# A change to a kernel

A Trainium2 kernel in Tile for eight cores. Each change is traced through the code before it is run; then its result is given, and at the end why.

## The reference

~~~python
import numpy as np
import jax
import jax.numpy as jnp
def _softmax(x, axis=-1):
    return jax.nn.softmax(x, axis=axis)
def _gelu(x):
    return jax.nn.gelu(x, approximate=True)
def _silu(x):
    return jax.nn.silu(x)
def _sigmoid(x):
    return jax.nn.sigmoid(x)
def _layernorm(x, axis=-1, eps=1e-05):
    m = jnp.mean(x, axis=axis, keepdims=True)
    v = jnp.var(x, axis=axis, keepdims=True)
    return (x - m) / jnp.sqrt(v + eps)
def _scatter_add(tgt, idx, src, axis=0):
    return tgt.at[idx].add(src)
def _segment_sum(src, seg, n):
    return jax.ops.segment_sum(src, seg, n)
kernel_name = 'mk_xattn_seq_d1_seqx_r4_0fcf36'
def setup_float32(seed: int=0):
    np.random.seed(seed)
    _w = jnp.asarray
    def _rec_inputs():
        import jax
        import jax.numpy as jnp
        _rk = jax.random.key(0)
        x = -0.0002928 + 1 * jax.random.normal(jax.random.fold_in(_rk, 1), (16, 256, 512), jnp.float32)
        _lenS = 256 - jax.random.randint(jax.random.fold_in(_rk, 7), (16,), 0, max(1, 256 // 4) + 1, jnp.int32)
        _lenS2 = 256 - jax.random.randint(jax.random.fold_in(_rk, 8), (16,), 0, max(1, 256 // 4) + 1, jnp.int32)
        _ctx_2048P = jax.random.normal(jax.random.fold_in(_rk, 11), (16, 16, 512), jnp.float32)
        _ctx_2048c = jax.random.dirichlet(jax.random.fold_in(_rk, 511), 0.3 * jnp.ones((16,), jnp.float32), (16, 256))
        _ctx_2048t = jnp.einsum('bsk,bkd->bsd', _ctx_2048c, _ctx_2048P)
        _ctx_2048t = _ctx_2048t * jax.lax.rsqrt(jnp.mean(jnp.square(_ctx_2048t)) + 1e-12) * 0.953939
        ctx_2048 = -1.39393e-06 + 0.999914 * (_ctx_2048t + 0.3 * jax.random.normal(jax.random.fold_in(_rk, 611), (16, 256, 512), jnp.float32))
        return (x, ctx_2048)
    x, ctx_2048 = _rec_inputs()
    def _L0_xattn_setup():
        import math
        import jax, jax.numpy as jnp
        import numpy as np
        C = 256
        H = 16
        DH = C // H
        EPS = 1e-05
        def pos_enc(c, T, dtype):
            pos = jnp.arange(T, dtype=jnp.float32)[:, None]
            div = jnp.exp(jnp.arange(0, c, 2, dtype=jnp.float32) * (-math.log(10000.0) / c))
            ang = pos * div
            pe = jnp.zeros((T, c), dtype=jnp.float32)
            pe = pe.at[:, 0::2].set(jnp.sin(ang)).at[:, 1::2].set(jnp.cos(ang))
            return pe.T.astype(dtype)
        def layer_norm(x, g, b):
            mu = jnp.mean(x, axis=-1, keepdims=True)
            var = jnp.mean(jnp.square(x - mu), axis=-1, keepdims=True)
            return (x - mu) * jax.lax.rsqrt(var + EPS) * g + b
        key = jax.random.key(0)
        ks = jax.random.split(key, 16)
        s = 1.0 / math.sqrt(C)
        inp = {'zt_prev': jax.random.normal(ks[0], (2, C, 512), jnp.float32), 'za': jax.random.normal(ks[1], (2, C, 512), jnp.float32), 'Wq': jax.random.normal(ks[2], (C, C), jnp.float32) * s, 'Wk': jax.random.normal(ks[3], (C, C), jnp.float32) * s, 'Wv': jax.random.normal(ks[4], (C, C), jnp.float32) * s, 'Wo': jax.random.normal(ks[5], (C, C), jnp.float32) * s, 'ln_q_g': jnp.ones((C,), jnp.float32), 'ln_q_b': jnp.zeros((C,), jnp.float32), 'ln_kv_g': jnp.ones((C,), jnp.float32), 'ln_kv_b': jnp.zeros((C,), jnp.float32), 'ffn_ln_g': jnp.ones((C,), jnp.float32), 'ffn_ln_b': jnp.zeros((C,), jnp.float32), 'W1': jax.random.normal(ks[6], (C, 2 * C), jnp.float32) * s, 'b1': jnp.zeros((2 * C,), jnp.float32), 'W2': jax.random.normal(ks[7], (2 * C, C), jnp.float32) * (1.0 / math.sqrt(2 * C)), 'b2': jnp.zeros((C,), jnp.float32)}
        return inp
    _L0_xattn_all = _L0_xattn_setup()
    _L0_xattn_in = {k: v for k, v in _L0_xattn_all.items() if k in ('Wq', 'Wk', 'Wv', 'Wo', 'ln_q_g', 'ln_q_b', 'ln_kv_g', 'ln_kv_b', 'ffn_ln_g', 'ffn_ln_b', 'W1', 'b1', 'W2', 'b2')}
    del _L0_xattn_all
    return {'x': x, 'ctx_2048': ctx_2048, 'L0_xattn_Wq': _L0_xattn_in['Wq'], 'L0_xattn_Wk': _L0_xattn_in['Wk'], 'L0_xattn_Wv': _L0_xattn_in['Wv'], 'L0_xattn_Wo': _L0_xattn_in['Wo'], 'L0_xattn_ln_q_g': _L0_xattn_in['ln_q_g'], 'L0_xattn_ln_q_b': _L0_xattn_in['ln_q_b'], 'L0_xattn_ln_kv_g': _L0_xattn_in['ln_kv_g'], 'L0_xattn_ln_kv_b': _L0_xattn_in['ln_kv_b'], 'L0_xattn_ffn_ln_g': _L0_xattn_in['ffn_ln_g'], 'L0_xattn_ffn_ln_b': _L0_xattn_in['ffn_ln_b'], 'L0_xattn_W1': _L0_xattn_in['W1'], 'L0_xattn_b1': _L0_xattn_in['b1'], 'L0_xattn_W2': _L0_xattn_in['W2'], 'L0_xattn_b2': _L0_xattn_in['b2']}
def reference_float32(x, ctx_2048, L0_xattn_Wq, L0_xattn_Wk, L0_xattn_Wv, L0_xattn_Wo, L0_xattn_ln_q_g, L0_xattn_ln_q_b, L0_xattn_ln_kv_g, L0_xattn_ln_kv_b, L0_xattn_ffn_ln_g, L0_xattn_ffn_ln_b, L0_xattn_W1, L0_xattn_b1, L0_xattn_W2, L0_xattn_b2):
    import jax
    import jax.numpy as jnp
    def _L0_xattn_ref(zt_prev, za, Wq, Wk, Wv, Wo, ln_q_g, ln_q_b, ln_kv_g, ln_kv_b, ffn_ln_g, ffn_ln_b, W1, b1, W2, b2):
        import math
        import jax, jax.numpy as jnp
        import numpy as np
        C = 256
        H = 16
        DH = C // H
        EPS = 1e-05
        def pos_enc(c, T, dtype):
            pos = jnp.arange(T, dtype=jnp.float32)[:, None]
            div = jnp.exp(jnp.arange(0, c, 2, dtype=jnp.float32) * (-math.log(10000.0) / c))
            ang = pos * div
            pe = jnp.zeros((T, c), dtype=jnp.float32)
            pe = pe.at[:, 0::2].set(jnp.sin(ang)).at[:, 1::2].set(jnp.cos(ang))
            return pe.T.astype(dtype)
        def layer_norm(x, g, b):
            mu = jnp.mean(x, axis=-1, keepdims=True)
            var = jnp.mean(jnp.square(x - mu), axis=-1, keepdims=True)
            return (x - mu) * jax.lax.rsqrt(var + EPS) * g + b
        B, _, Tq = zt_prev.shape
        Tk = za.shape[-1]
        q = jnp.transpose(zt_prev + pos_enc(C, Tq, zt_prev.dtype)[None], (0, 2, 1))
        kv = jnp.transpose(za + pos_enc(C, Tk, za.dtype)[None], (0, 2, 1))
        q = layer_norm(q, ln_q_g, ln_q_b)
        kv = layer_norm(kv, ln_kv_g, ln_kv_b)
        def split(x):
            Bt, T, _ = x.shape
            return jnp.transpose(x.reshape(Bt, T, H, DH), (0, 2, 1, 3))
        Q = split(q @ Wq)
        K = split(kv @ Wk)
        V = split(kv @ Wv)
        attn = jnp.einsum('bhqd,bhkd->bhqk', Q, K) / math.sqrt(DH)
        ctx = jnp.einsum('bhqk,bhkd->bhqd', jax.nn.softmax(attn, axis=-1), V)
        ctx = jnp.transpose(ctx, (0, 2, 1, 3)).reshape(B, Tq, C)
        y = ctx @ Wo
        r = y + q
        h = layer_norm(r, ffn_ln_g, ffn_ln_b)
        h = jax.nn.gelu(h @ W1 + b1, approximate=False) @ W2 + b2
        out = h + r
        return jnp.transpose(out, (0, 2, 1))
    x = _L0_xattn_ref(x, ctx_2048, L0_xattn_Wq, L0_xattn_Wk, L0_xattn_Wv, L0_xattn_Wo, L0_xattn_ln_q_g, L0_xattn_ln_q_b, L0_xattn_ln_kv_g, L0_xattn_ln_kv_b, L0_xattn_ffn_ln_g, L0_xattn_ffn_ln_b, L0_xattn_W1, L0_xattn_b1, L0_xattn_W2, L0_xattn_b2)
    return x
_drawn_inputs = setup_float32
def setup_float32(seed=0):
    import zlib
    import numpy as np
    out = dict(_drawn_inputs(seed))
    spreads = {'L0_xattn_ln_q_g': (1.0, 0.2),
     'L0_xattn_ln_q_b': (0.0, 0.1),
     'L0_xattn_ln_kv_g': (1.0, 0.2),
     'L0_xattn_ln_kv_b': (0.0, 0.1),
     'L0_xattn_ffn_ln_g': (1.0, 0.2),
     'L0_xattn_ffn_ln_b': (0.0, 0.1),
     'L0_xattn_b1': (0.0, 0.1),
     'L0_xattn_b2': (0.0, 0.1)}
    factors = {}
    for name, (base, spread) in spreads.items():
        noise = np.random.default_rng([zlib.crc32(name.encode()), seed]).standard_normal(out[name].shape)
        drawn = base * np.exp(spread * noise) if base else spread * noise
        out[name] = jnp.asarray(drawn.astype(out[name].dtype))
    for name, factor in factors.items():
        out[name] = (out[name] * factor).astype(out[name].dtype)
    return out
def setup_inputs():
    return {k: jnp.asarray(v).astype(jnp.bfloat16) for k, v in setup_float32(0).items()}
def reference(**inputs):
    out = reference_float32(**{k: v.astype(jnp.float32) for k, v in inputs.items()})
    return jax.tree.map(lambda v: v.astype(jnp.bfloat16), out)
~~~

## The kernel

This version passes the check below. Parts that the changes do not touch are left out, as marked.

~~~python
import math
import numpy as np
import ml_dtypes
import concourse.bass as bass
import concourse.tile as tile
from concourse import mybir
from concourse.libnrt import get_dma_mask_from_physical, logical_to_physical_core_id
BF = mybir.dt.bfloat16
F32 = mybir.dt.float32
I32 = mybir.dt.int32
ALU = mybir.AluOpType
ACT = mybir.ActivationFunctionType
AX = mybir.AxisListType
ET = mybir.EngineType
C, T, H, DH, NB = 256, 512, 16, 16, 2
EPS = 1e-5
SAFE_QK2 = 57600.0
SPEC = 8
def input_shard_spec():
    ax = ("core_a", "core_b", "hbm")
    return {"x": (ax, None, None), "ctx_2048": (ax, None, None)}
def _consts():
# ... lines 23 to 34 left out
    small = np.concatenate([ident, mean, ones, blk], axis=1)
    return pe.astype(ml_dtypes.bfloat16), small.astype(ml_dtypes.bfloat16), np.concatenate([blk, ident[:, 64:68], ident[:, 0:4]], axis=1).astype(np.float32)
def kernel(tc: tile.TileContext, ins: dict, outs: list) -> None:
    nc = tc.nc
    W = {k.replace("L0_xattn_", ""): v for k, v in ins.items()}
# ... lines 40 to 44 left out
    with ExitStack() as es:
        pool = lambda name, bufs, **k: es.enter_context(tc.tile_pool(name=name, bufs=bufs, **k))
        cst = pool("cst", 1)
        wk = pool("wk", 2)
        pp = pool("pp", 10)
        psS = pool("psS", 3, space=bass.MemoryType.PSUM)
        psV = pool("psV", 1, space=bass.MemoryType.PSUM)
        psM = pool("psM", 1, space=bass.MemoryType.PSUM)
        pieces = [(0, 0, T), (1, 0, 256), (1, 256, 128), (1, 384, 128)]
        land = [cst.tile([128, 8, 2 * n], BF, name=f"land{i}") for i, (_, _, n) in enumerate(pieces)]
        cc = es.enter_context(
            tc.collective(replica_groups=[list(range(8))], shared_outs=[l[:] for l in land], sems=4)
        )
        es.enter_context(tc.manual_schedule(engines={ET.Activation, ET.DVE, ET.PE, ET.Pool}))
        mm = nc.tensor.matmul
        V, G, A = nc.vector, nc.gpsimd, nc.scalar
        xr = [cst.tile([128, 2, T], BF, name=f"xr{b}") for b in range(NB)]
        cr = [cst.tile([128, 2, T], BF, name=f"cr{b}") for b in range(NB)]
        pe = cst.tile([128, 2, T], BF, name="pe")
        small = cst.tile([128, 392], BF, name="small")
        mask = cst.tile([128, 16], F32, name="mask")
        wqkv = cst.tile([128, 2, 3, C], BF, name="wqkv")
# ... lines 67 to 69 left out
        def ldv(eng, n):
            k = 4 if n == "b1" else 2
            vec[n] = cst.tile([128, k], BF, name="v_" + n)
            eng.dma_start(out=vec[n][:], in_=W[n].rearrange("(k p) -> p k", p=128))
        for k in range(2):
            nc.sync.dma_start(out=xr[0][:, k], in_=view(x_d, 0)[:, k])
            A.dma_start(out=pe[:, k], in_=pe_d[:, k * T : k * T + T])
        nc.sync.dma_start(out=small[:], in_=small_d[:])
        nc.sync.dma_start(out=cr[0][:], in_=view(c_d, 0))
        A.preload_act_table_set("natural_log_exp_and_others")
        ldw(nc.sync, 0, "Wq")
        ldw(nc.sync, 1, "Wk")
        for n in ("ln_q_g", "ln_kv_g", "ln_q_b"):
            ldv(G, n)
        G.dma_start(out=mask[:], in_=mask_d[:])
        ldw(nc.sync, 2, "Wv")
        nc.sync.dma_start(out=cr[1][:], in_=view(c_d, 1))
        nc.sync.dma_start(out=xr[1][:], in_=view(x_d, 1))
        wo = cst.tile([128, 2, C], BF, name="wo")
        w1 = cst.tile([128, 2, 2 * C], BF, name="w1")
        w2 = cst.tile([128, 4, C], BF, name="w2")
        ident, meanm, ones, blk = (small[:, 0:128], small[:, 128:256], small[:, 256:384], small[:, 384:392])
        QM = [cst.tile([128, H, T], BF, name=f"QM{b}") for b in range(NB)]
        KA = [[cst.tile([128, T], BF, name=f"KA{b}{e}") for e in range(2)] for b in range(NB)]
        KB = [[cst.tile([128, T], BF, name=f"KB{b}{e}") for e in range(2)] for b in range(NB)]
        VA = [cst.tile([128, 4, H, 17], BF, name=f"VA{b}") for b in range(NB)]
        neghalf = cst.tile([128, 4], F32, name="neghalf")
        zero = cst.tile([128, T], BF, name="zero")
# ... lines 98 to 102 left out
        for e in range(2):
            V.memset(KB[0][e][0:64, :], 1.0)
        zb = lambda n: zero[:].unsqueeze(1).to_broadcast([128, n, T])
        nc.sync.dma_start(out=QM[0][:, 8:16, :], in_=zb(8))
        def misc(shape, dt=F32, big=False):
            if big:
                return psS.tile(shape, dt, name="S")
            return psM.tile(shape, dt, name="M")
        wc = cst.tile([128, 2, 3, C], BF, name="wc")
        w1c = cst.tile([128, 2, 2 * C], BF, name="w1c")
        bq = cst.tile([128, 2], F32, name="bq")
        b1f = cst.tile([128, 4], F32, name="b1f")
        b2f = cst.tile([128, 2], F32, name="b2f")
        gf = cst.tile([128, 2], F32, name="gf")
        bqf = cst.tile([128, 2], F32, name="bqf")
        bvc = cst.tile([128, 2], BF, name="bvc")
        gkf = cst.tile([128, 2], F32, name="gkf")
        def matvec(ps, w, v, n):
            for m in range(n):
                for k in range(2):
                    mm(ps[:, m : m + 1], w[:, k, m * 128 : m * 128 + 128], v[:, k : k + 1], start=k == 0, stop=k == 1)
        def prep_w1():
            wg = wk.tile([128, 2, 2 * C], BF, name="qraw", bufs=1)
            for k in range(2):
                V.tensor_scalar(wg[:, k, :], w1[:, k], vec["ffn_ln_g"][:, k : k + 1], None, ALU.mult)
            yield
            ps = misc([128, T])
            for k in range(2):
                mm(ps[:], meanm, wg[:, k, :], start=k == 0, stop=k == 1)
            for k in range(2):
                V.tensor_tensor(w1c[:, k], wg[:, k, :], ps[:], ALU.subtract)
            yield
        def prep_bias():
            ps = misc([128, 8])
            matvec(ps[:, 0:2], wqkv[:, :, 2, :], vec["ln_kv_b"], 2)
            matvec(ps[:, 2:6], w1, vec["ffn_ln_b"], 4)
            V.tensor_copy(bvc[:], ps[:, 0:2])
            V.tensor_tensor(b1f[:], ps[:, 2:6], vec["b1"][:], ALU.add)
            V.tensor_copy(b2f[:], vec["b2"][:])
            yield
            ps = misc([128, 2])
            matvec(ps, wo, bvc, 2)
            V.tensor_tensor(bqf[:], ps[:], vec["ln_q_b"][:], ALU.add)
            yield
        def stat_mm(ps, xp, sq, n):
            for i, src in enumerate((xp, sq)):
                for t in range(n // 128):
                    for k in range(2):
                        mm(ps[:, i, t : t + 1], src[:, k, t * 128 : t * 128 + 128], meanm[:, 0:1], start=k == 0, stop=k == 1)
        def rstd_steps(ps, n, res, act=False):
            nt = n // 128
            st = wk.tile([128, 2, 4], F32, name="st", bufs=4)
            rs = wk.tile([128, 4], F32, name="rs", bufs=4)
# ... lines 156 to 158 left out
            nm2 = wk.tile([128, 4], F32, name="nm2")
            V.scalar_tensor_tensor(nm2[:, :nt], st[:, 0, :nt], -1.0, st[:, 0, :nt], ALU.mult, ALU.mult)
            yield
            ve = wk.tile([128, 4], F32, name="ve")
            V.scalar_tensor_tensor(ve[:, :nt], st[:, 1, :nt], EPS, nm2[:, :nt], ALU.add, ALU.add)
            if act:
                ln = wk.tile([128, 4], F32, name="ln")
# ... lines 166 to 170 left out
        def rstd(ps, n):
            res = []
            for _ in rstd_steps(ps, n, res):
                pass
            return res
        def diag(col, n):
            dg = wk.tile([128, T], BF, name="dg")
            for t in range(n // 128):
                V.tensor_scalar(dg[:, t * 128 : t * 128 + 128], ident, col[:, t : t + 1], None, ALU.mult)
            return dg
        def proj(ps, i, e, src):
            for k in range(2):
                mm(ps, wc[:, k, i, e * 128 : e * 128 + 128], src[:, k, :], start=k == 0, stop=k == 1)
        rq = [cst.tile([128, 2, T], BF, name=f"rq{b}") for b in range(NB)]
        bcs = [cst.tile([128, 3, T], BF, name=f"bcs{b}") for b in range(NB)]
        qcs = [cst.tile([128, 2, T], BF, name=f"qc{b}") for b in range(NB)]
        cp = [cst.tile([128, 2, T], BF, name=f"cp{b}") for b in range(NB)]
        xp = [cst.tile([128, 2, T], BF, name=f"xp{b}") for b in range(NB)]
        flag = [cst.tile([1, 1], I32, name=f"flag{b}") for b in range(NB)]
        st_x, rs_x, rs_c = {}, {}, {}
        def k_done(b, e):
            G.tensor_copy(KB[b][e][64:128, :], KA[b][e][64:128, :])
        def q_mask(b, e, qt, j, E=V):
            E.tensor_scalar(QM[b][:, 8 * e + j, :], qt, bq[:, e : e + 1], mask[:, j : j + 1], ALU.add, ALU.mult)
        def q_done(b, e, qt, js):
            V.tensor_scalar(qcs[b][:, e, :], qt, bq[:, e : e + 1], None, ALU.add)
            for j in js:
                nc.sync.dma_start(out=QM[b][16 * j : 16 * j + 16, 8 * e + j, :], in_=qcs[b][16 * j : 16 * j + 16, e, :])
        def job_k(b, e):
            ps = misc([128, T])
            proj(ps[:], 1, e, cp[b])
            V.tensor_tensor(KA[b][e][:], ps[:], bcs[b][:, 0, :], ALU.mult)
            k_done(b, e)
        def job_q(b, e):
            ps = misc([128, T])
            proj(ps[:], 0, e, xp[b])
            qt = wk.tile([128, T], BF, name="qt")
            V.tensor_tensor(qt[:], ps[:], bcs[b][:, 1, :], ALU.mult)
            q_done(b, e, qt[:], range(8))
        def job_v(b, tt):
            ps = misc([128, 2, C]) if b or tt else psV.tile([128, 2, C], F32, name="pv")
            for t in range(2):
                kt = tt * 2 + t
                for k in range(2):
                    mm(ps[:, t, :], cp[b][:, k, kt * 128 : kt * 128 + 128], wc[:, k, 2, :], start=k == 0, stop=k == 1)
            for t in range(2):
                kt = tt * 2 + t
                V.tensor_scalar(
                    VA[b][:, kt, :, 0:16], ps[:, t, :].rearrange("p (h d) -> p h d", h=H), rs_c[b][:, kt : kt + 1], None, ALU.mult
                )
        def job_bc(b, i, col):
            dg = diag(col, T)
            yield
            ps = misc([128, T])
            mm(ps[:], ones, dg[:], start=True, stop=True)
            V.tensor_copy(bcs[b][:, i, :], ps[:])
            yield
        def job_mr(b):
            mr = wk.tile([128, 4], F32, name="mr")
            V.tensor_tensor(mr[:], st_x[b][:, 0, :], rs_x[b][:], ALU.mult)
            yield from job_bc(b, 2, mr)
        def job_res(b):
            for k in range(2):
                G.tensor_tensor(rq[b][:, k, :], xp[b][:, k, :], bcs[b][:, 1, :], ALU.mult)
                G.tensor_tensor(rq[b][:, k, :], rq[b][:, k, :], bcs[b][:, 2, :], ALU.subtract)
            yield
            yield
            yield
            yield
            yield
            for k in range(2):
                V.tensor_scalar(rq[b][:, k, :], rq[b][:, k, :], gf[:, k : k + 1], bqf[:, k : k + 1], ALU.mult, ALU.add)
            yield
        sqq = {}
        def job_sq(b):
            sqq[b] = wk.tile([128, 2, 2, T], BF, name="sqq", bufs=1)
            for e in range(2):
                (V if b + e else G).tensor_tensor(sqq[b][:, 1, e], KA[b][e][:], KA[b][e][:], ALU.mult)
            V.tensor_tensor(sqq[b][:, 0], qcs[b][:], qcs[b][:], ALU.mult)
        def job_check(b):
# ... lines 251 to 255 left out
            mx = wk.tile([128, 2], BF, name="mx")
# ... lines 257 to 261 left out
            m2 = wk.tile([1, 2], F32, name="m2")
            V.tensor_reduce(m2[:], ps[:], AX.X, ALU.max)
            pr = wk.tile([1, 1], F32, name="pr")
# ... lines 265 to 267 left out
        sq = [wk.tile([128, 2, T], BF, name="sq") for _ in range(2)]
        wg = wk.tile([128, 2, 3, C], BF, name="wg0", bufs=1)
        pa = psS.tile([128, 2, T], F32, name="S")
        pb = psS.tile([128, 2, T], F32, name="S")
        pc = psS.tile([128, 2, T], F32, name="S")
        qraw = wk.tile([128, 2, T], BF, name="qraw", bufs=1)
        kraw = wk.tile([128, 2, T], BF, name="kraw", bufs=1)
        def wgain(i, k, g, E):
            E.tensor_scalar(wg[:, k, i, :], wqkv[:, k, i, :], g[:, k : k + 1], None, ALU.mult)
        def wcentre(i, ps, part, ks=(0, 1)):
            for k in ks:
                if part == 0:
                    mm(ps, meanm, wg[:, k, i, :], start=k == 0, stop=k == 1)
                else:
                    V.tensor_tensor(wc[:, k, i, :], wg[:, k, i, :], ps, ALU.subtract)
        pw = psV.tile([128, T], F32, name="pv")
        def warm(n):
            for _ in range(n):
                mm(pw[:], zero[:, 0:128], zero[:], start=True, stop=True)
        def diag2(dg, col, on):
            for t, E in on:
                o = dg[:, t * 128 : t * 128 + 128]
                if E is A:
                    A.activation(o, ident, ACT.Copy, scale=col[:, t : t + 1])
                else:
                    E.tensor_scalar(o, ident, col[:, t : t + 1], None, ALU.mult)
        def warm2(n):
            for _ in range(n):
                mm(pc[:, 1, :], zero[:, 0:128], zero[:], start=True, stop=True)
# ... lines 297 to 304 left out
        stx = psM.tile([128, 2, 4], F32, name="M")
# ... lines 306 to 319 left out
        dgx = wk.tile([128, T], BF, name="dg")
        diag2(dgx, rs_x[0], ((0, G), (1, G), (2, A), (3, A)))
        wcentre(0, pa[:, 0, 0:C], 0)
        stc = psV.tile([128, 2, 4], F32, name="pv")
        stat_mm(stc, cp[0], sq[1], T)
        wcentre(1, pb[:, 0, 0:C], 0)
        psb = psM.tile([128, 2], F32, name="M")
# ... lines 327 to 339 left out
        dgc = wk.tile([128, T], BF, name="dg")
# ... lines 341 to 345 left out
        pk1 = psM.tile([128, T], F32, name="M")
        proj(pk1[:], 1, 1, cp[0])
        pq1 = psV.tile([128, T], F32, name="pv")
        proj(pq1[:], 0, 1, xp[0])
        qt0 = wk.tile([128, T], BF, name="qt")
# ... lines 351 to 363 left out
        def ksel(b, h):
            return (KA if h % 8 < 4 else KB)[b][h // 8]
        def fill(b):
            for e in range(2):
                V.memset(KA[b][e][64:96, :], 1.0)
            for g in range(4):
                row = 64 if g % 2 == 0 else 0
                mt = wk.tile([128, 4, 128], BF, name="mt", bufs=1)
                V.memset(mt[:], 0.0)
                for t in range(4):
                    for j in range(4):
                        ps = psM.tile([128, T], F32, name="M")
                        mm(ps[:], QM[b][:, 4 * g + j, t * 128 : t * 128 + 128], ksel(b, 4 * g)[:], start=True, stop=True)
                        V.tensor_reduce(mt[:, t, row + j : row + j + 1], ps[:], AX.X, ALU.max, negate=True)
                ps = psM.tile([128, T], F32, name="M")
                for t in range(4):
                    mm(ps[:, t * 128 : t * 128 + 128], mt[:, t], ident, start=True, stop=True)
                for j in range(4):
                    col = 8 + 4 * (g % 2) + j
                    V.scalar_tensor_tensor(QM[b][:, 4 * g + j, :], ps[:], mask[:, col : col + 1], QM[b][:, 4 * g + j, :],
                                           ALU.mult, ALU.add)
        def guard(b, engines):
            val = nc.values_load(flag[b][0:1, 0:1], engines=engines, min_val=0, max_val=1,
                                 skip_runtime_bounds_check_because="a comparison writes 0 or 1")
            return tc.If(val != 0)
        ctx = [cst.tile([128, n // 128, C], BF, name=f"ctx{i}") for i, (_, _, n) in enumerate(pieces)]
        class Unit:
            def __init__(self, piece, pair, kk):
                self.b, self.q0, self.nq = pieces[piece]
                self.piece, self.pair, self.kk = piece, pair, kk
                self.kpb = T // self.nq if self.nq in (128, 256) else 1
                self.ctx = ctx[piece]
            def first(self):
                return self.pair % 2 == 0 and self.kk == 0
            def tiles(self):
                for jj in range(2):
                    for m in range(self.kpb):
                        yield jj, 2 * self.pair + jj, self.kk * self.kpb + m, m * self.nq
            def qk(self, S=None):
                self.S = S if S is not None else psS.tile([128, 2, T], F32, name="S")
                for jj, h, kt, o in self.tiles():
                    mm(self.S[:, jj, o : o + self.nq], ksel(self.b, h)[:, kt * 128 : kt * 128 + 128],
                       QM[self.b][:, h, self.q0 : self.q0 + self.nq], start=True, stop=True)
            def ex(self, again=False):
                n = self.nq * self.kpb
                if not again:
                    self.P = pp.tile([128, 2, T], BF, name="P")
                A.activation(self.P[:, :, :n], self.S[:, :, :n], ACT.Exp, scale=0.25)
            def pvm(self, state):
                ntq = self.nq // 128
                g = self.pair // 2
                first = self.first()
                if first:
                    state["pv"] = psV.tile([128, ntq, 4, 17], F32, name="pv")
                pv = state["pv"]
                for jj, h, kt, o in self.tiles():
                    for t in range(ntq):
                        mm(pv[:, t, h % 4, :], self.P[:, jj, o + t * 128 : o + t * 128 + 128], VA[self.b][:, kt, h, :],
                           start=first, stop=kt == 3, skip_group_check=True)
                        first = False
                if self.pair % 2 == 1 and self.kk == 4 // self.kpb - 1:
                    rc = wk.tile([128, 4, 4], F32, name="rc")
                    V.reciprocal(rc[:, :ntq], pv[:, :, :, 16])
                    V.tensor_tensor(
                        self.ctx[:, :, 64 * g : 64 * g + 64].rearrange("p t (j d) -> p t j d", j=4),
                        pv[:, :, :, 0:16],
                        rc[:, :ntq].unsqueeze(3).to_broadcast([128, ntq, 4, 16]),
                        ALU.mult,
                    )
        def units(piece):
            nq = pieces[piece][2]
            kpb = T // nq if nq in (128, 256) else 1
            return [Unit(piece, p, kk) for p in range(8) for kk in range(4 // kpb)]
        ob = [cst.tile([128, 2, n], BF, name=f"ob{i}") for i, (_, _, n) in enumerate(pieces)]
        hs = [cst.tile([128, 4, n], BF, name=f"hs{i}") for i, (_, _, n) in enumerate(pieces)]
        hp = [cst.tile([128, 4, n], F32, name=f"hp{i}") for i, (_, _, n) in enumerate(pieces[:1])]
        rr = [cst.tile([128, 2, n], BF, name=f"rr{i}") for i, (_, _, n) in enumerate(pieces)]
        cT = [cst.tile([128, 2, n], BF, name=f"cT{i}") for i, (_, _, n) in enumerate(pieces)]
        rz = [cst.tile([128, 2, n], BF, name=f"rz{i}") for i, (_, _, n) in enumerate(pieces)]
        rsr = {}
        def p_tr(i, ks=(0, 1), big=False):
            ntq = pieces[i][2] // 128
            tp = misc([128, 2, T], BF, big=big)
            for k in ks:
                for t in range(ntq):
                    nc.tensor.transpose(tp[:, k, t * 128 : t * 128 + 128], ctx[i][:, t, k * 128 : k * 128 + 128], ident)
            n = pieces[i][2]
            V.tensor_copy(cT[i][:, ks[0] : ks[-1] + 1, :], tp[:, ks[0] : ks[-1] + 1, :n])
        def p_wo(i, ms):
            b, q0, n = pieces[i]
            ps = misc([128, len(ms), n])
            for a, m in enumerate(ms):
                for k in range(2):
                    mm(ps[:, a, :], wo[:, k, m * 128 : m * 128 + 128], cT[i][:, k, :], start=k == 0, stop=k == 1)
            sl = slice(ms[0], ms[-1] + 1)
            V.tensor_tensor(rr[i][:, sl, :], ps[:], rq[b][:, sl, q0 : q0 + n], ALU.add)
        def p_sq(i):
            sq = wk.tile([128, 2, T], BF, name="sq")
            V.tensor_tensor(sq[:, :, : pieces[i][2]], rr[i][:], rr[i][:], ALU.mult)
            return sq
        def p_stat(i, sq):
            n = pieces[i][2]
            ps = misc([128, 2, 4])
            stat_mm(ps, rr[i], sq, n)
            rsr[i] = rstd(ps, n)[1]
        def p_bc(i):
            n = pieces[i][2]
            dg = diag(rsr[i], n)
            yield
            ps = misc([128, T])
            mm(ps[:, :n], ones, dg[:, :n], start=True, stop=True)
            bc = wk.tile([128, T], BF, name="bcr")
            V.tensor_copy(bc[:, :n], ps[:, :n])
            for k in range(2):
                V.tensor_tensor(rz[i][:, k, :], rr[i][:, k, :], bc[:, :n], ALU.mult)
            yield
        def hp1():
            hp.append(wk.tile([128, 4, pieces[1][2]], F32, name="sqq", bufs=1))
        def w1_mm(ps, i, m):
            for k in range(2):
                mm(ps, w1c[:, k, m * 128 : m * 128 + 128], rz[i][:, k, :], start=k == 0, stop=k == 1)
        def p_w1(i, ms):
            n = pieces[i][2]
            ps = misc([128, len(ms), n])
            for a, m in enumerate(ms):
                w1_mm(ps[:, a, :], i, m)
            for a, m in enumerate(ms):
                V.tensor_scalar(hp[i][:, m, :], ps[:, a, :], b1f[:, m : m + 1], None, ALU.add)
        def gelu(i):
            A.activation(hs[i][:], hp[i][:], ACT.Gelu)
        def p_w2(i, ms, big=False):
            n = pieces[i][2]
            ps = misc([128, len(ms), n], big=big)
            for a, m in enumerate(ms):
                for k in range(4):
                    mm(ps[:, a, :], w2[:, k, m * 128 : m * 128 + 128], hs[i][:, k, :], start=k == 0, stop=k == 3)
            for a, m in enumerate(ms):
                V.scalar_tensor_tensor(ob[i][:, m, :], ps[:, a, :], b2f[:, m : m + 1], rr[i][:, m, :], ALU.add, ALU.add)
        def send(i):
            b, q0, n = pieces[i]
            dst = lambda k: out_d[:, k * 128 : k * 128 + 128, q0 : q0 + n].rearrange("(r b) p t -> b p r t", b=2)[b]
            for arm in tc.SwitchCoreId([ET.Pool, ET.SP], n=128):
                rank = arm.logical % 8
                to = logical_to_physical_core_id(arm.logical - rank, arm.node_id_4)
                me = int(arm) % 128
                if rank:
                    cc.remote_dma(
                        land[i][:, rank, :], ob[i][:].rearrange("p k t -> p (k t)"), remote_sem=cc.sems[i],
                        pid=to % 8, routing_id=arm.pa.rid, dma_engine_mask=get_dma_mask_from_physical(me, to),
                    )
                else:
                    cc.wait_entry_barrier(synchronizes=[land[i][:]])
                    tot = 0
                    for r in range(1, 8):
                        src = logical_to_physical_core_id(arm.logical + r, arm.node_id_4)
                        tot += bin(get_dma_mask_from_physical(src, to)).count("1")
                    cc.wait_inc(cc.sems[i], tot, acquire=[land[i][:]])
                    for k in range(2):
                        nc.sync.dma_start(out=dst(k)[:, 0], in_=ob[i][:, k, :])
                        nc.sync.dma_start(out=dst(k)[:, 1:8], in_=land[i][:, 1:8, k * n : k * n + n])
        U = units(0) + units(1) + units(2) + units(3)
        n0, n1, n2 = 32, 48, 56
        at = {}
        def put(u, f):
            at.setdefault(u, []).append(f)
        def spread(us, make):
            box = []
            def go():
                if not box:
                    box.append(make())
                next(box[0])
            for u in us:
                put(u, go)
        def v0():
            psv = psV.tile([128, C], F32, name="pv")
            wcentre(2, psv[:], 0)
            wcentre(2, psv[:], 1)
        sqs = {}
        chk0 = job_check(0)
        def sq1(src, key):
            sqs[key] = wk.tile([128, 2, T], BF, name="sq")
            G.tensor_tensor(sqs[key][:], src[:], src[:], ALU.mult)
        def stat1(src, key):
            ps = misc([128, 2, 4])
            stat_mm(ps, src, sqs[key], T)
            return rstd(ps, T)
        def stat1c():
            rs_c[1] = stat1(cp[1], "c")[1]
        def stat1x():
            st_x[1], rs_x[1] = stat1(xp[1], "x")
        def x1():
            V.tensor_tensor(xp[1][:], xr[1][:], pe[:], ALU.add)
            sqs["x"] = wk.tile([128, 2, T], BF, name="sq")
            V.tensor_tensor(sqs["x"][:], xp[1][:], xp[1][:], ALU.mult)
        def k01():
            qt = wk.tile([128, T], BF, name="qt")
            V.tensor_tensor(qt[:], qraw[:, 1, :], pc[:, 0, :], ALU.mult)
            q_done(0, 0, qt0[:], range(4, 8))
            q_done(0, 1, qt[:], range(8))
            nc.sync.dma_start(out=QM[1][:], in_=zb(16))
            nc.sync.dma_start(out=wo[:], in_=W["Wo"].rearrange("(k p) c -> p k c", p=128))
            nc.sync.dma_start(out=w1[:], in_=W["W1"].rearrange("(k p) c -> p k c", p=128))
            nc.sync.dma_start(out=w2[:], in_=W["W2"].rearrange("(k p) c -> p k c", p=128))
            job_sq(0)
            for e in range(2):
                k_done(0, e)
            G.tensor_tensor(cp[1][:], cr[1][:], pe[:], ALU.add)
            sq1(cp[1], "c")
            for n in ("ln_kv_b", "ffn_ln_g", "ffn_ln_b", "b1", "b2"):
                ldv(G, n)
        def ones1():
            for e in range(2):
                G.memset(KB[1][e][0:64, :], 1.0)
# ... lines 577 to 585 left out
        put(10, stat1x)
        spread((11, 12), lambda: job_bc(1, 0, rs_c[1]))
        spread((13, 14), lambda: job_bc(1, 1, rs_x[1]))
        put(16, lambda: job_k(1, 0))
        put(18, lambda: job_q(1, 0))
        put(20, lambda: job_k(1, 1))
        put(22, lambda: job_q(1, 1))
        put(23, lambda: job_sq(1))
        spread((26, 27), lambda: job_check(1))
        put(28, lambda: job_v(1, 0))
        put(30, lambda: job_v(1, 1))
        put(23, lambda: V.tensor_copy(gf[:], vec["ln_q_g"][:]))
        spread((32, 33), lambda: job_mr(0))
        spread((34, 35), lambda: job_mr(1))
        spread((36, 37), prep_bias)
        spread((34, 35, 36, 37, 38, 39), lambda: job_res(0))
        spread((37, 39), prep_w1)
        spread((38, 39, 40, 41, 42, 45), lambda: job_res(1))
        put(40, lambda: p_tr(0))
        put(42, lambda: p_wo(0, (0,)))
        put(43, lambda: p_wo(0, (1,)))
        put(43, lambda: sqs.__setitem__("r0", p_sq(0)))
        put(45, lambda: p_stat(0, sqs["r0"]))
        spread((47, 48), lambda: p_bc(0))
        put(49, lambda: p_tr(1))
        put(50, lambda: p_wo(1, (0, 1)))
        put(50, lambda: sqs.__setitem__("r1", p_sq(1)))
        put(51, lambda: p_w1(0, (0,)))
        put(52, lambda: p_stat(1, sqs["r1"]))
        put(53, lambda: p_w1(0, (1,)))
        spread((54, 55), lambda: p_bc(1))
        put(55, lambda: p_w1(0, (2,)))
        put(56, lambda: p_w1(0, (3,)))
        put(57, hp1)
        put(57, lambda: p_w1(1, (0, 1)))
        put(58, lambda: p_w1(1, (2, 3)))
        put(59, lambda: gelu(0))
        put(59, lambda: gelu(1))
        put(59, lambda: A.preload_act_table_set("natural_log_exp_and_others"))
        put(59, lambda: p_tr(2))
        put(60, lambda: p_wo(2, (0, 1)))
        put(60, lambda: sqs.__setitem__("r2", p_sq(2)))
        put(60, lambda: p_w2(0, (0,)))
        put(60, lambda: p_w2(0, (1,)))
        put(60, lambda: send(0))
        put(60, lambda: p_stat(2, sqs["r2"]))
        put(61, lambda: p_w2(1, (0, 1)))
        put(61, lambda: send(1))
        spread((61, 62), lambda: p_bc(2))
        U[0].qk()
        U[1].qk()
        state = {}
        done = 0
        for i, u in enumerate(U):
            u.ex()
            if i + 2 < len(U):
                U[i + 2].qk()
            lag = SPEC if i < SPEC else max(1, 2 * SPEC - i - 1)
# ... lines 644 to 648 left out
            if i == SPEC - 1:
                with guard(0, [ET.PE, ET.DVE, ET.Activation]):
                    fill(0)
                    for w in U[:SPEC]:
                        w.qk(U[SPEC].S)
                        w.ex(again=True)
                    for w in U[SPEC : SPEC + 2]:
                        w.qk(w.S)
            if i + 3 == n0:
                with guard(1, [ET.PE, ET.DVE]):
                    fill(1)
        A.preload_act_table_set("gelu_and_others")
        b, q0, n = pieces[3]
        p_tr(3, (0,))
        while done < len(U):
            U[done].pvm(state)
            done += 1
        def ffn1(i):
            ph = psS.tile([128, 2, T], F32, name="S")
            for m in range(4):
                w1_mm(ph[:, 0, m * 128 : m * 128 + 128], i, m)
            return ph
        def act(i, src):
            for m in range(4):
                A.activation(hs[i][:, m, :], src[:, m * 128 : m * 128 + 128], ACT.Gelu, bias=b1f[:, m : m + 1])
        def ffn2(i):
            po = psS.tile([128, 2, T], F32, name="S")
            for m in range(2):
                for k in range(4):
                    mm(po[:, m, :n], w2[:, k, m * 128 : m * 128 + 128], hs[i][:, k, :], start=k == 0, stop=k == 3)
            return po
        def ffn3(i, po):
            for m in range(2):
                V.scalar_tensor_tensor(ob[i][:, m, :], po[:, m, :n], b2f[:, m : m + 1], rr[i][:, m, :], ALU.add, ALU.add)
        act(2, ffn1(2)[:, 0])
        p_tr(3, (1,))
        ps = misc([128, 2, n])
        for m in range(2):
            for k in range(2):
                mm(ps[:, m, :], wo[:, k, m * 128 : m * 128 + 128], cT[3][:, k, :], start=k == 0, stop=k == 1)
        V.tensor_tensor(rr[3][:], ps[:], rq[b][:, :, q0 : q0 + n], ALU.add)
        sq3 = p_sq(3)
        ps = misc([128, 2, 4])
        stat_mm(ps, rr[3], sq3, n)
        _, rs = rstd(ps, n)
        po = ffn2(2)
        ph = psS.tile([128, 2, T], F32, name="S")
        for m in range(4):
            for k in range(2):
                mm(ph[:, 0, m * 128 : m * 128 + 128], w1c[:, k, m * 128 : m * 128 + 128], rr[3][:, k, :], start=k == 0, stop=k == 1)
        ffn3(2, po)
        send(2)
        dg = diag(rs, n)
        pbc = misc([128, T])
        mm(pbc[:, :n], ones, dg[:, :n], start=True, stop=True)
        bc = wk.tile([128, T], BF, name="bcr")
        V.tensor_copy(bc[:, :n], pbc[:, :n])
        hn = wk.tile([128, 4, 128], F32, name="kraw", bufs=1)
        V.tensor_tensor(hn[:], ph[:, 0, :].rearrange("p (m t) -> p m t", m=4),
                        bc[:, :n].unsqueeze(1).to_broadcast([128, 4, n]), ALU.mult)
        act(3, hn[:].rearrange("p m t -> p (m t)"))
        ffn3(3, ffn2(3))
        send(3)
~~~

## The check

Each version is built for the chip and then run in the instruction-level simulator with its race detector on. The run must end, and the outputs must be finite and agree with the reference within bounds. A version can fail by a data race, a semaphore race, a deadlock, NaN or inf, wrong values, a read of memory that it has not written, or a refusal by the build. The simulator fills memory that was never written with NaN and refuses most reads of bytes that still belong to an earlier tile. Tile gives a tile its slot at its first write; tiles of one tag take their slots in the order in which the code first writes them, while other ready work may be reordered; a deadlock over slots is found when the kernel is built. The race detector takes semaphore waits and drains, with what follows from them, as order. Queue order serves between TensorE's matmuls and transposes, except in the row-tile case below; on another engine it does not order a compute instruction's write after an earlier compute instruction's read, whatever the distance. It also counts as data races, when nothing orders them, two engines on one PSUM bank and 32-partition quadrant, reads included; two matmuls from different row tiles of one tiling mode into one bank and quadrant; and two Pool instructions in which different Q7 cores both read or both write the same 16 partitions, the cores being counted from each operand's start partition. A wait on an engine's compute instruction covers its earlier compute instructions. Most reads of SBUF or PSUM bytes last written under another tensor's name are refused, padding included.

## Change 1, to the kernel above

~~~diff
--- before.py
+++ after.py
@@ -50,10 +50,10 @@
         psS = pool("psS", 3, space=bass.MemoryType.PSUM)
         psV = pool("psV", 1, space=bass.MemoryType.PSUM)
         psM = pool("psM", 1, space=bass.MemoryType.PSUM)
-        pieces = [(0, 0, T), (1, 0, 256), (1, 256, 128), (1, 384, 128)]
-        land = [cst.tile([128, 8, 2 * n], BF, name=f"land{i}") for i, (_, _, n) in enumerate(pieces)]
+        pieces = [(0, 0, T), (1, 0, 256), (1, 256, 256)]
+        land = [cst.tile([128, 2, 8, n], BF, name=f"land{i}") for i, (_, _, n) in enumerate(pieces)]
         cc = es.enter_context(
-            tc.collective(replica_groups=[list(range(8))], shared_outs=[l[:] for l in land], sems=4)
+            tc.collective(replica_groups=[list(range(8))], shared_outs=[l[:] for l in land], sems=5)
         )
         es.enter_context(tc.manual_schedule(engines={ET.Activation, ET.DVE, ET.PE, ET.Pool}))
         mm = nc.tensor.matmul
@@ -499,7 +499,7 @@
                     mm(ps[:, a, :], w2[:, k, m * 128 : m * 128 + 128], hs[i][:, k, :], start=k == 0, stop=k == 3)
             for a, m in enumerate(ms):
                 V.scalar_tensor_tensor(ob[i][:, m, :], ps[:, a, :], b2f[:, m : m + 1], rr[i][:, m, :], ALU.add, ALU.add)
-        def send(i):
+        def send(i, ks=(0, 1), sem=0):
             b, q0, n = pieces[i]
             dst = lambda k: out_d[:, k * 128 : k * 128 + 128, q0 : q0 + n].rearrange("(r b) p t -> b p r t", b=2)[b]
             for arm in tc.SwitchCoreId([ET.Pool, ET.SP], n=128):
@@ -507,22 +507,25 @@
                 to = logical_to_physical_core_id(arm.logical - rank, arm.node_id_4)
                 me = int(arm) % 128
                 if rank:
-                    cc.remote_dma(
-                        land[i][:, rank, :], ob[i][:].rearrange("p k t -> p (k t)"), remote_sem=cc.sems[i],
-                        pid=to % 8, routing_id=arm.pa.rid, dma_engine_mask=get_dma_mask_from_physical(me, to),
-                    )
+                    for k in ks:
+                        cc.remote_dma(
+                            land[i][:, k, rank, :], ob[i][:, k, :], remote_sem=cc.sems[sem + k * (len(ks) == 1)],
+                            pid=to % 8, routing_id=arm.pa.rid, dma_engine_mask=get_dma_mask_from_physical(me, to),
+                        )
                 else:
-                    cc.wait_entry_barrier(synchronizes=[land[i][:]])
+                    here = [land[i][:, k] for k in ks]
+                    cc.wait_entry_barrier(synchronizes=here)
                     tot = 0
                     for r in range(1, 8):
                         src = logical_to_physical_core_id(arm.logical + r, arm.node_id_4)
                         tot += bin(get_dma_mask_from_physical(src, to)).count("1")
-                    cc.wait_inc(cc.sems[i], tot, acquire=[land[i][:]])
-                    for k in range(2):
+                    for k in ks:
                         nc.sync.dma_start(out=dst(k)[:, 0], in_=ob[i][:, k, :])
-                        nc.sync.dma_start(out=dst(k)[:, 1:8], in_=land[i][:, 1:8, k * n : k * n + n])
-        U = units(0) + units(1) + units(2) + units(3)
-        n0, n1, n2 = 32, 48, 56
+                    cc.wait_inc(cc.sems[sem + ks[0] * (len(ks) == 1)], tot * len(ks), acquire=here)
+                    for k in ks:
+                        nc.sync.dma_start(out=dst(k)[:, 1:8], in_=land[i][:, k, 1:8, :])
+        U = units(0) + units(1) + units(2)
+        n0 = len(units(0))
         at = {}
         def put(u, f):
             at.setdefault(u, []).append(f)
@@ -595,43 +598,33 @@
         put(28, lambda: job_v(1, 0))
         put(30, lambda: job_v(1, 1))
         put(23, lambda: V.tensor_copy(gf[:], vec["ln_q_g"][:]))
-        spread((32, 33), lambda: job_mr(0))
-        spread((34, 35), lambda: job_mr(1))
-        spread((36, 37), prep_bias)
-        spread((34, 35, 36, 37, 38, 39), lambda: job_res(0))
-        spread((37, 39), prep_w1)
-        spread((38, 39, 40, 41, 42, 45), lambda: job_res(1))
-        put(40, lambda: p_tr(0))
-        put(42, lambda: p_wo(0, (0,)))
-        put(43, lambda: p_wo(0, (1,)))
-        put(43, lambda: sqs.__setitem__("r0", p_sq(0)))
-        put(45, lambda: p_stat(0, sqs["r0"]))
-        spread((47, 48), lambda: p_bc(0))
-        put(49, lambda: p_tr(1))
-        put(50, lambda: p_wo(1, (0, 1)))
-        put(50, lambda: sqs.__setitem__("r1", p_sq(1)))
-        put(51, lambda: p_w1(0, (0,)))
-        put(52, lambda: p_stat(1, sqs["r1"]))
-        put(53, lambda: p_w1(0, (1,)))
-        spread((54, 55), lambda: p_bc(1))
-        put(55, lambda: p_w1(0, (2,)))
-        put(56, lambda: p_w1(0, (3,)))
-        put(57, hp1)
-        put(57, lambda: p_w1(1, (0, 1)))
-        put(58, lambda: p_w1(1, (2, 3)))
-        put(59, lambda: gelu(0))
-        put(59, lambda: gelu(1))
-        put(59, lambda: A.preload_act_table_set("natural_log_exp_and_others"))
-        put(59, lambda: p_tr(2))
-        put(60, lambda: p_wo(2, (0, 1)))
-        put(60, lambda: sqs.__setitem__("r2", p_sq(2)))
-        put(60, lambda: p_w2(0, (0,)))
-        put(60, lambda: p_w2(0, (1,)))
-        put(60, lambda: send(0))
-        put(60, lambda: p_stat(2, sqs["r2"]))
-        put(61, lambda: p_w2(1, (0, 1)))
-        put(61, lambda: send(1))
-        spread((61, 62), lambda: p_bc(2))
+        spread((24, 25), lambda: job_mr(0))
+        spread((26, 27, 28, 29, 33, 34), lambda: job_res(0))
+        spread((31, 32), prep_bias)
+        spread((31, 33), prep_w1)
+        spread((33, 34), lambda: job_mr(1))
+        spread((35, 36, 37, 38, 39, 41), lambda: job_res(1))
+        put(35, lambda: p_tr(0))
+        put(36, lambda: p_wo(0, (0,)))
+        put(37, lambda: p_wo(0, (1,)))
+        put(37, lambda: sqs.__setitem__("r0", p_sq(0)))
+        put(39, lambda: p_stat(0, sqs["r0"]))
+        spread((41, 42), lambda: p_bc(0))
+        for m in range(4):
+            put(43 + m, lambda m=m: p_w1(0, (m,)))
+        put(48, lambda: gelu(0))
+        put(48, lambda: A.preload_act_table_set("natural_log_exp_and_others"))
+        put(49, lambda: p_w2(0, (0,)))
+        put(51, lambda: p_w2(0, (1,)))
+        put(51, lambda: send(0))
+        put(53, lambda: p_tr(1))
+        put(54, lambda: p_wo(1, (0, 1)))
+        put(54, lambda: sqs.__setitem__("r1", p_sq(1)))
+        put(56, lambda: p_stat(1, sqs["r1"]))
+        spread((58, 59), lambda: p_bc(1))
+        put(60, hp1)
+        put(60, lambda: p_w1(1, (0, 1)))
+        put(61, lambda: p_w1(1, (2, 3)))
         U[0].qk()
         U[1].qk()
         state = {}
@@ -658,54 +651,47 @@
                 with guard(1, [ET.PE, ET.DVE]):
                     fill(1)
         A.preload_act_table_set("gelu_and_others")
-        b, q0, n = pieces[3]
-        p_tr(3, (0,))
+        gelu(1)
+        b, q0, n = pieces[2]
+        p_tr(2, (0,))
         while done < len(U):
             U[done].pvm(state)
             done += 1
-        def ffn1(i):
-            ph = psS.tile([128, 2, T], F32, name="S")
-            for m in range(4):
-                w1_mm(ph[:, 0, m * 128 : m * 128 + 128], i, m)
-            return ph
-        def act(i, src):
-            for m in range(4):
-                A.activation(hs[i][:, m, :], src[:, m * 128 : m * 128 + 128], ACT.Gelu, bias=b1f[:, m : m + 1])
-        def ffn2(i):
+        p_tr(2, (1,))
+        ps = misc([128, 2, n])
+        for k in range(2):
+            for m in range(2):
+                mm(ps[:, m, :], wo[:, k, m * 128 : m * 128 + 128], cT[2][:, k, :], start=k == 0, stop=k == 1, skip_group_check=True)
+        V.tensor_tensor(rr[2][:], ps[:], rq[b][:, :, q0 : q0 + n], ALU.add)
+        sq2 = p_sq(2)
+        def ffn2(i, m):
             po = psS.tile([128, 2, T], F32, name="S")
-            for m in range(2):
-                for k in range(4):
-                    mm(po[:, m, :n], w2[:, k, m * 128 : m * 128 + 128], hs[i][:, k, :], start=k == 0, stop=k == 3)
+            for k in range(4):
+                mm(po[:, 0, :n], w2[:, k, m * 128 : m * 128 + 128], hs[i][:, k, :], start=k == 0, stop=k == 3)
             return po
-        def ffn3(i, po):
-            for m in range(2):
-                V.scalar_tensor_tensor(ob[i][:, m, :], po[:, m, :n], b2f[:, m : m + 1], rr[i][:, m, :], ALU.add, ALU.add)
-        act(2, ffn1(2)[:, 0])
-        p_tr(3, (1,))
-        ps = misc([128, 2, n])
-        for m in range(2):
-            for k in range(2):
-                mm(ps[:, m, :], wo[:, k, m * 128 : m * 128 + 128], cT[3][:, k, :], start=k == 0, stop=k == 1)
-        V.tensor_tensor(rr[3][:], ps[:], rq[b][:, :, q0 : q0 + n], ALU.add)
-        sq3 = p_sq(3)
+        def ffn3(i, m, po):
+            V.scalar_tensor_tensor(ob[i][:, m, :], po[:, 0, :n], b2f[:, m : m + 1], rr[i][:, m, :], ALU.add, ALU.add)
+        po = [ffn2(1, m) for m in range(2)]
         ps = misc([128, 2, 4])
-        stat_mm(ps, rr[3], sq3, n)
+        stat_mm(ps, rr[2], sq2, n)
         _, rs = rstd(ps, n)
-        po = ffn2(2)
         ph = psS.tile([128, 2, T], F32, name="S")
         for m in range(4):
             for k in range(2):
-                mm(ph[:, 0, m * 128 : m * 128 + 128], w1c[:, k, m * 128 : m * 128 + 128], rr[3][:, k, :], start=k == 0, stop=k == 1)
-        ffn3(2, po)
-        send(2)
+                mm(ph[:, m // 2, (m % 2) * n : (m % 2) * n + n], w1c[:, k, m * 128 : m * 128 + 128], rr[2][:, k, :],
+                   start=k == 0, stop=k == 1)
+        for m in range(2):
+            ffn3(1, m, po[m])
         dg = diag(rs, n)
         pbc = misc([128, T])
         mm(pbc[:, :n], ones, dg[:, :n], start=True, stop=True)
         bc = wk.tile([128, T], BF, name="bcr")
         V.tensor_copy(bc[:, :n], pbc[:, :n])
-        hn = wk.tile([128, 4, 128], F32, name="kraw", bufs=1)
-        V.tensor_tensor(hn[:], ph[:, 0, :].rearrange("p (m t) -> p m t", m=4),
-                        bc[:, :n].unsqueeze(1).to_broadcast([128, 4, n]), ALU.mult)
-        act(3, hn[:].rearrange("p m t -> p (m t)"))
-        ffn3(3, ffn2(3))
-        send(3)
+        send(1, sem=1)
+        hn = wk.tile([128, 4, n], F32, name="sqq2", bufs=1)
+        for m in range(4):
+            V.tensor_tensor(hn[:, m], ph[:, m // 2, (m % 2) * n : (m % 2) * n + n], bc[:, :n], ALU.mult)
+            A.activation(hs[2][:, m, :], hn[:, m], ACT.Gelu, bias=b1f[:, m : m + 1])
+        for m in range(2):
+            ffn3(2, m, ffn2(2, m))
+            send(2, (m,), sem=2)
~~~

### Trace

1. The diff in order:
   - `pieces` drops to three; the last is (1, 256, 256). `land[i]` becomes `[128, 2, 8, n]`, and `sems` goes 4 to 5.
   - `send` takes `ks` and `sem`. It issues one remote DMA per k, counts `tot * len(ks)`, stores rank 0's own rows before the wait, and reads `land[i][:, k, 1:8, :]`.
   - `U` is three lists and `n0 = len(units(0))`.
   - The `put` table moves earlier: job_mr, job_res, prep_bias, prep_w1, p_tr, p_wo, p_stat, p_bc, p_w1, gelu, p_w2 and send.
   - The tail runs `gelu(1)`, then piece 2: p_tr, an inline Wo product (k outside m, `skip_group_check=True`), ffn2 per m, a two-bank `ph`, a new tag `sqq2`, and two sends on sems 2 and 3.

2. Shapes of `land`. The remote destination `land[i][:, k, rank, :]` is [128, n] and the source `ob[i][:, k, :]` is [128, n]. The store `land[i][:, k, 1:8, :]` is [128, 7, n], and `dst(k)[:, 1:8]` is p, r, t = [128, 7, n]. Rank 0's slot is never written, and it is never read because of `1:8`. The shapes agree.

3. Semaphore indices. `send(0)` has len(ks) = 2, so both k use sems[0]. `send(1, sem=1)` uses sems[1]. `send(2, (0,), sem=2)` uses sems[2], and `send(2, (1,), sem=2)` uses 2 + 1 = 3. The waits use `sem + ks[0] * (len(ks) == 1)`: 0, 1, 2 and 3. No two sends share one, so no wait can be filled by another send. For sends 0 and 1, each of seven ranks posts two DMAs with the same mask, so the total is `tot * 2`; for piece 2 it is `tot * 1`. Only the full count releases the reads. The rank-0 stores moved ahead of the wait read `ob`, which is local and whose producer Tile tracks. This closes.

4. Unit counts. units(0): nq = 512, kpb = 1, 8 * 4 = 32. units(1) and units(2): kpb = 2, 8 * 2 = 16 each. The sum is 64, and guard(1) stays at i = 29. ctx[0] ends at unit 31. For i at or above 16 the lag is `max(1, 2 * SPEC - i - 1)` = 1, so unit 31's pvm falls around i = 32 (the loop that issues it is left out). `p_tr(0)` stands at 35 and `p_tr(1)` at 53, against last unit 47. Both have room.

5. Does any moved job read before its writer?
   - `job_mr(0)` at 24, 25 writes bcs[0][:, 2]; `job_res(0)` first reads it at 26.
   - `job_res(0)`'s sixth call at 34 reads gf (23) and bqf (`prep_bias` at 31, 32). `p_wo(0)` reads rq[0] at 36, 37.
   - `job_mr(1)` at 33, 34 precedes `job_res(1)` at 35; its last call at 41 precedes `p_wo(1)` at 54.
   - w1c is finished at 33; `p_w1(0)` starts at 43. hp[0] is complete at 46 and gelu(0) is at 48. `p_w2` follows at 49 and 51, then send(0).
   - `hp1` at 60 appends index 1 before `p_w1(1)` at 60 and 61, and `gelu(1)` comes after the loop.
   Each read has its writer earlier in the code.

6. Tags held across yields. psM has one slot. `prep_bias` and `prep_w1` each take and finish a tile within one step; `job_bc` takes its tile only after its yield. `job_res` holds no PSUM. `job_check` at 26 and 27 is partly left out, but the new neighbour there is only `job_res(0)`. Tag `st` has four slots, for x0, c0, x1 and c1; the fifth, at 39, comes after job_mr(1) has read st_x[1] at 33. No slot cycle appears.

7. SBUF growth is `sqq2`, 4 * 256 * 4 = 4096 bytes; `hp1` fits tag sqq (4096 each). Printed cst tiles add to about 162,896 bytes of larger tiles. The large wk tags plus pp come to about 43,008, `sqq2` adds 4,096, and small tiles at 32-byte padding about 1,424. That is near 211,424 against about 208 KiB. It fits by roughly 1.4 KiB on the printed lines. Lines left out may allocate more, so some risk of refusal remains, with no visible line showing it.

8. PSUM slots in the tail. psS has three: po[0], po[1] and `ph`. `ffn2(2, 0)` needs a fourth and waits for `ffn3(1, 0, po[0])`, which is issued earlier and depends on nothing later. `ph` puts m = 0, 1 in bank 0 and m = 2, 3 in bank 1, with k inside m, so every group closes before the next `start`. This is sound.

9. The inline Wo product has the opposite nesting: `for k in range(2): for m in range(2): mm(ps[:, m, :], ..., start=k == 0, stop=k == 1, skip_group_check=True)`. `ps = misc([128, 2, n])` with n = 256 in fp32 is 2 * 256 * 4 = 2048 bytes, one bank: m = 0 in columns 0-255, m = 1 in 256-511. Does the second group's `start` disturb the first?

10. Run by hand. By the Trainium skill's PSUM page, a first matmul clears the written bits of the whole 2 KiB bank on the quadrants it writes, and a later matmul without the flag overwrites where a bit is clear.
   - k=0, m=0: the bank's bits are cleared; columns 0-255 hold A0, bits set.
   - k=0, m=1: the bank's bits are cleared again, columns 0-255 included; columns 256-511 hold B0, bits set.
   - k=1, m=0: no start; the bits of columns 0-255 are clear, so A1 overwrites A0.
   - k=1, m=1: bits set, so the result is B0 + B1.
   TensorE completes matmuls in program order, so this happens on every schedule. All 128 partitions, hence all quadrants, are affected.

11. What follows: `rr[2][:, 0, :]` is A1 + rq instead of A0 + A1 + rq, losing the contribution of attention channels 0-127 to output channels 0-127. Contrast pvm, which sets `start` only on the first matmul in its bank, and the old tail and `p_wo`, which keep k inside m. `skip_group_check=True` turns off the check that might object. The values remain finite, since A1 is written data. The loss reaches every odd batch, tokens 256-511: directly in half the channels and, through the mean square, the W1 product and Gelu, in the others. The missing term is half of the attention output, comparable to the residual's own scale rather than to bf16 rounding.

12. Remaining tail: `hn` is written per m before Gelu reads it. `ob[2][:, m]` is written by ffn3 before each `send`. rc, dg and bcr have fresh tiles. Nothing else opens there.

13. Weighing: the bank-wide clear in step 10 is certain and raises no error, so it can only show in the comparison. The tight space total of step 7 would strike earlier but is not shown by any line. The forecast is finite, wrong output for the last piece.

Verdict before the run: it gives wrong values (chance of passing: 4 in 100).

### Result

The version gave wrong values.

~~~text
AssertionError: relative error 1.102276e-01 > 2e-2
assert 0.11022758304965773 < 0.02
~~~

## Trying a fix

Steps 9 to 11 of the trace found this fault: the second `start` in the bank of `ps` makes A1 overwrite A0. The reported relative error, 1.102276e-01 against the bound 2e-2, fits that finite loss in `rr[2]`. One start per bank is needed.

~~~diff
--- before.py
+++ after.py
@@ -662,5 +662,5 @@
         for k in range(2):
             for m in range(2):
-                mm(ps[:, m, :], wo[:, k, m * 128 : m * 128 + 128], cT[2][:, k, :], start=k == 0, stop=k == 1, skip_group_check=True)
+                mm(ps[:, m, :], wo[:, k, m * 128 : m * 128 + 128], cT[2][:, k, :], start=k == 0 and m == 0, stop=k == 1, skip_group_check=True)
         V.tensor_tensor(rr[2][:], ps[:], rq[b][:, :, q0 : q0 + n], ALU.add)
         sq2 = p_sq(2)
~~~

Only the first of the four matmuls clears the bank. The k=0, m=1 product finds clear bits and overwrites; both k=1 products find set bits and add, as `pvm` already relies on. The nesting stays, and no tile, count or space total changes. The small remaining risk is a second numerical error in the moved jobs, hidden behind the first; the trace finds a writer before each read. Chance of passing: 93 in 100.

The patched version passed the check.

The pass confirms that one `start` for the shared bank is enough and that the check finds no second fault behind the first; the patched version was not run on a chip. One `start` per bank is needed only with this nesting: with k inside m, as before the change, each group may have its own. The patch cures the fault and adds no order. It gives up nothing of the change: the loop nesting stays, and so does `skip_group_check=True`, as in `pvm`. The printed lines show no other place to mend.

## Why change 1 failed

The deciding rule is on the Trainium skill's PSUM page: a matmul with the first flag clears the written bits of its whole bank on the quadrants it writes, and a matmul without the flag overwrites where a bit is clear. Before the change the tail kept k inside m, so each group ended before the next `start`. A chip would be harmed: the page reports this overwrite as measured on trn2, with no error raised.

The trace in hindsight. The forecast made before the first run was right. Steps 9 and 10 decided it, and step 11 named the lost term.

Step 1 is false for piece 1 in "The `put` table moves earlier": `p_tr(1)` goes from 49 to 53, `p_wo(1, (0, 1))` from 50 to 54 and `p_stat(1, sqs["r1"])` from 52 to 56, while `gelu(1)` and the send of piece 1 go to the tail. The forecast does not rest on it.

The pass of the patched version, which keeps these lines, settles the doubt over space in step 7 and bears out steps 3 and 8 on `send` and `psS`. Step 7's margin depended on left-out lines, as did the pvm timing in step 4 and the `job_check` remark in step 6.

To carry over. When a change swaps the loops of several accumulation groups or adds `skip_group_check=True`, compute the bytes of the output tile: if two groups share a bank and quadrant, check that no group's `start` comes while another that has already written there still has matmuls to add, and that a group without a `start` of its own finds its bits clear when it begins, or zeros in its place.
